# A change to a kernel

A Trainium2 kernel in Tile for eight cores. Each change is traced through the code before it is run; then its result is given, and at the end why.

## The inputs

From the reference program:

~~~python
kernel_name = 'mk_cond_resid_d4_seqx_r8_10d49c'
~~~

The reference program's inputs, by name, type and shape, before any split over the cores:

~~~text
x: bfloat16 [128, 32, 128]
cond_8: bfloat16 [128, 8]
L0_cond_skill_gate: bfloat16 [8, 128, 512]
L0_cond_skill_up: bfloat16 [8, 128, 512]
L0_cond_skill_down: bfloat16 [8, 512, 128]
L0_cond_shared_gate: bfloat16 [128, 512]
L0_cond_shared_up: bfloat16 [128, 512]
L0_cond_shared_down: bfloat16 [512, 128]
L1_cond_W_base: bfloat16 [128, 128]
L1_cond_b_base: bfloat16 [128]
L1_cond_As: bfloat16 [8, 16, 128]
L1_cond_Bs: bfloat16 [8, 128, 16]
L2_cond_weight: bfloat16 [8, 128, 128]
L2_cond_mask: bfloat16 [128, 128]
L2_cond_bias: bfloat16 [128]
L3_cond_W_up: bfloat16 [8, 256, 128]
L3_cond_b_up: bfloat16 [8, 256]
L3_cond_W_gate: bfloat16 [8, 256, 128]
L3_cond_b_gate: bfloat16 [8, 256]
L3_cond_W_down: bfloat16 [8, 128, 256]
L3_cond_b_down: bfloat16 [8, 128]
~~~

## The kernel

This version passes the check below.

~~~python
import concourse.bass as bass
from concourse.libnrt import CoreAddress, get_dma_mask_from_physical, logical_to_physical_core_id
from concourse import mybir
from concourse.dve_ops import TENSOR_MUL_SAT
BF = mybir.dt.bfloat16
F32 = mybir.dt.float32
AF = mybir.ActivationFunctionType
OP = mybir.AluOpType
AX = mybir.AxisListType
ET = mybir.EngineType
E, B = 8, 16
WD_ON_DVE = [2, 3, 13]
Z_ENGINE = "vvpvapvaapvvpavvpavpapvvpvvvpvvv"
ON_ACT = {'x2': [1, 1, 1, 1, 1], 'x3': [1, 1, 1, 1, 1], 'od': [1, 1, 1, 1, 1], 'mine': [1, 1, 1, 1, 1]}
BANKS = {'A': ['pg', 'pg', 'pg', 'pg', 'pg'], 'B': ['sel', 'sel', 'sel', 'sel', 'sel'], 'C': ['pu', 'pu', 'pu', 'pu', 'pu'], 'D': ['pg', 'pg', 'pg', 'pg', 'pg'], 'F': ['sel', 'sel', 'sel', 'sel', 'sel']}
GROUPS = [(0, 4), (4, 4), (8, 3), (11, 3), (14, 2)]
A8 = ("core_a", "core_b", "hbm")
def input_shard_spec():
    return {"x": (A8, None, None), "cond_8": (A8, None), "L3_cond_W_up": (A8, None, None),
            "L3_cond_W_gate": (A8, None, None), "L3_cond_W_down": (A8, None, None)}
def kernel(tc, ins, outs):
    nc = tc.nc
    with tc.sbuf_pool(name="sb", bufs=1) as sb, tc.sbuf_pool(name="wk", bufs=3) as wk, \
            tc.psum_pool(name="ps", bufs=1) as ps:
        body(tc, nc, ins, outs, sb, wk, ps)
def body(tc, nc, ins, outs, sb, wk, ps):
    pe, act, dve, pool, sp = nc.tensor, nc.scalar, nc.vector, nc.gpsimd, nc.sync
    def T(name, shape, dt=BF):
        return sb.tile(shape, dt, name=name)
    def P(name, shape, tag, dt=F32):
        return ps.tile(shape, dt, name=name, tag=tag, bufs={"pg": 3, "pu": 3, "sel": 2}[tag])
    def mm(out, lhsT, rhs, start=True, stop=True, **k):
        pe.matmul(out=out, lhsT=lhsT, rhs=rhs, start=start, stop=stop, **k)
    outer = tc.manual_schedule(engines={ET.PE, ET.SP})
    outer.__enter__()
    region = tc.manual_schedule(engines={ET.DVE, ET.Activation, ET.Pool})
    region.__enter__()
    cond = T("cond", [B, E])
    sp.dma_start(out=cond[:], in_=ins["cond_8"][:, :])
    x = T("x", [128, 4, 128])
    sp.dma_start(out=x[:], in_=ins["x"][:, :, :].rearrange("b (q j) d -> (b q) j d", j=4))
    act.preload_act_table(AF.Gelu_apprx_tanh)
    wb, as_, bs = T("wb", [128, 128]), T("as", [128, 128]), T("bs", [128, E, 16])
    gw, uw, dw = [], [], []
    for n in range(E + 1):
        gw.append(T(f"gw{n}", [128, 512]))
        uw.append(T(f"uw{n}", [128, 512]))
        dw.append(T(f"dw{n}", [128, 4, 128]))
    loads = {}
    def load_expert(n):
        g, u, d = [ins[f"L0_cond_shared_{k}"][:, :] if n == 0 else ins[f"L0_cond_skill_{k}"][n - 1] for k in ("gate", "up", "down")]
        loads["g", n] = sp.dma_start(out=gw[n][:], in_=g)
        loads["u", n] = sp.dma_start(out=uw[n][:], in_=u)
        sp.dma_start(out=dw[n][:], in_=d.rearrange("(p c) d -> p c d", c=4))
    w3u, w3g, w3d = T("w3u", [128, 2, 128]), T("w3g", [128, 2, 128]), T("w3d", [128, 256])
    w2, mk = T("w2", [128, 8, 128]), T("mk", [128, 128])
    sp.dma_start(out=w3u[:], in_=ins["L3_cond_W_up"][0].rearrange("(c h) d -> h c d", c=2))
    sp.dma_start(out=w3g[:], in_=ins["L3_cond_W_gate"][0].rearrange("(c h) d -> h c d", c=2))
    sp.dma_start(out=w3d[:], in_=ins["L3_cond_W_down"][0])
    sp.dma_start(out=bs[:], in_=ins["L1_cond_Bs"][:, :, :].rearrange("e o r -> o e r"))
    sp.dma_start(out=mk[:], in_=ins["L2_cond_mask"][:, :])
    bb, b2, bia = T("bb", [128, 1]), T("b2", [128, 1]), T("bia", [128, 640])
    dve.memset(bia[:], 0.0)
    load_expert(0)
    load_expert(1)
    for e in range(2, 4):
        load_expert(e)
    sp.dma_start(out=w2[:], in_=ins["L2_cond_weight"][:, :, :].rearrange("g (l o) t -> (g l) o t", l=16))
    for e in range(4, E + 1):
        load_expert(e)
    sp.dma_start(out=bb[:], in_=ins["L1_cond_b_base"][:].unsqueeze(1))
    sp.dma_start(out=b2[:], in_=ins["L2_cond_bias"][:].unsqueeze(1))
    sp.dma_start(out=bia[0:E, 0:256], in_=ins["L3_cond_b_up"][:, :])
    sp.dma_start(out=bia[0:E, 256:512], in_=ins["L3_cond_b_gate"][:, :])
    sp.dma_start(out=bia[0:E, 512:640], in_=ins["L3_cond_b_down"][:, :])
    wall, walld = T("wall", [128, 8, 512]), T("walld", [128, 8, 256])
    every = [T(f"every{g}", [16 * n, 8, 256]) for g, (_, n) in enumerate(GROUPS)]
    cctx = tc.collective(replica_groups=[list(range(8))], shared_outs=[wall[:], walld[:]] + [t[:] for t in every], sems=len(GROUPS) + 2)
    cc = cctx.__enter__()
    warm, ones = T("warm", [128, 128]), T("ones", [128, 512])
    od = [T(f"od{g}", [128, 96 + 16 * n]) for g, (_, n) in enumerate(GROUPS)]
    dve.memset(warm[:], 0.0)
    pwarm = P("pwarm", [128, 512], "sel")
    def keep_warm(n, out=pwarm):
        for _ in range(n):
            mm(out[:], warm[:], warm[:].unsqueeze(1).broadcast_to([128, 4, 128]))
    keep_warm(6)
    ident, identf = T("ident", [128, 128]), T("identf", [B, B], F32)
    pool.memset(ident[:], 0.0)
    pool.affine_select(out=ident[:], in_=ident[:], compare_op=OP.not_equal, fill=1.0, base=0, pattern=[[-1, 128]], channel_multiplier=1)
    tri = T("tri", [B, B])
    pool.memset(tri[:], 32.0)
    pool.affine_select(out=tri[:], in_=tri[:], compare_op=OP.is_ge, fill=0.0, base=0, pattern=[[1, B]], channel_multiplier=-1)
    iot = T("iot", [B, E], F32)
    pool.iota(iot[:], pattern=[[1, E]], base=0, channel_multiplier=0, allow_small_or_imprecise_dtypes=True)
    base = T("base", [1, E])
    pool.iota(base[:], pattern=[[512, E]], base=-32, channel_multiplier=0, allow_small_or_imprecise_dtypes=True)
    one, c32 = T("one", [1, B]), T("c32", [B, 1])
    pool.memset(one[:], 1.0)
    pool.memset(c32[:], 32.0)
    idw = T("idw", [B, 2, B], F32)
    for k in range(2):
        pool.tensor_scalar(out=idw[:, k], in0=ident[0:B, 0:B], scalar1=512.0 / (k + 1), scalar2=None, op0=OP.mult)
    pool.tensor_copy(out=identf[:], in_=ident[0:B, 0:B])
    xs = T("xs", [128, E, 512])
    pool.memset(xs[:, :, 0:32], 0.0)
    crep = T("crep", [B, E, 16])
    pool.tensor_copy(out=crep[:], in_=cond[:].unsqueeze(2).broadcast_to([B, E, 16]))
    pool.dma_start(out=wb[:], in_=ins["L1_cond_W_base"][:, :])
    pool.dma_start(out=as_[:], in_=ins["L1_cond_As"][:, :, :].rearrange("e r c -> (e r) c"))
    dl, ohtok = T("dl", [128, 16], F32), T("ohtok", [128, B, 32])
    dve.memset(ohtok[:], 0.0)
    dve.memset(ones[:], 1.0)
    for g, (_, n) in enumerate(GROUPS):
        dve.memset(od[g][:, 32 * n:], 0.0)
    dve.tensor_reduce(out=dl[:], in_=ident[:].rearrange("p (e l) -> p l e", e=E), axis=AX.X, op=OP.add)
    mx, mi = T("mx", [B, E]), T("mi", [B, E], mybir.dt.uint32)
    dve.max(out=mx[:], in_=cond[:])
    dve.max_index(out=mi[:], in_max=mx[:], in_values=cond[:])
    df, th, w12 = T("df", [B, 1], F32), T("th", [B, 1], F32), T("w12", [B, 2], F32)
    mif = T("mif", [B, 2], F32)
    dve.tensor_copy(out=mif[:], in_=mi[:, 0:2])
    dve.tensor_tensor(out=df[:], in0=mx[:, 0:1], in1=mx[:, 1:2], op=OP.subtract)
    oh = T("oh", [B, 2, E])
    dve.tensor_tensor(out=oh[:], in0=iot[:].unsqueeze(1).broadcast_to([B, 2, E]), in1=mif[:].unsqueeze(2).broadcast_to([B, 2, E]), op=OP.is_equal)
    act.activation(out=th[:], in_=df[:], func=AF.Tanh, scale=0.5)
    i16 = ident[0:B, 0:B]
    pcum = P("pcum", [B, E], "sel")
    mm(pcum[:], one[:], base[:], stop=False)
    mm(pcum[:], tri[:], oh[:, 0], start=False, stop=False)
    mm(pcum[:], tri[:], oh[:, 1], start=False)
    xt = T("xt", [128, 512])
    pxt = P("pxt", [128, 4, 128], "pg", BF)
    for j in range(4):
        pe.transpose(out=pxt[:, j], in_=x[:, j, :], identity=ident[:])
    pyc = P("pyc", [128, B], "pu")
    mm(pyc[:], crep[:].rearrange("b e l -> b (e l)"), i16)
    yc, yb, yc2 = T("yc", [128, B], F32), T("yb", [128, 16, B]), T("yc2", [128, B], F32)
    act.copy(out=xt[:].rearrange("p (q j) -> p j q", j=4), in_=pxt[:])
    act.copy(out=yc[:], in_=pyc[:])
    posf, junk = T("posf", [B, 2], F32), T("junk", [B, 2, E], F32)
    for k in range(2):
        dve.scalar_tensor_tensor(out=junk[:, k], in0=pcum[:], scalar=1.0, in1=oh[:, k], op0=OP.mult, op1=OP.mult, accum_out=posf[:, k:k + 1])
    prow = P("prow", [1, 72], "sel")
    mm(prow[:, 40:72], mif[:, 0:1], idw[:].rearrange("p k b -> p (k b)"))
    mm(prow[:, 32:40], c32[:], oh[:, 0], stop=False)
    mm(prow[:, 32:40], c32[:], oh[:, 1], start=False)
    for k in range(2):
        mm(prow[:, B * k:B * k + B], posf[:, k:k + 1], identf[:])
    dve.tensor_scalar(out=w12[:, 0:1], in0=th[:], scalar1=0.5, scalar2=0.5, op0=OP.mult, op1=OP.add)
    dve.tensor_scalar(out=w12[:, 1:2], in0=th[:], scalar1=-0.5, scalar2=0.5, op0=OP.mult, op1=OP.add)
    whl = T("whl", [B, 2, 2])
    dve.tensor_copy(out=whl[:, 0], in_=w12[:])
    dve.tensor_tensor(out=whl[:, 1], in0=w12[:], in1=whl[:, 0], op=OP.subtract)
    idx = T("idx", [1, 72], mybir.dt.int32)
    dve.tensor_copy(out=idx[:, 0:32], in_=prow[:, 0:32])
    dve.tensor_scalar(out=idx[:, 32:40], in0=prow[:, 32:40], scalar1=32.0, scalar2=None, op0=OP.max)
    dve.tensor_copy(out=idx[:, 40:72], in_=prow[:, 40:72])
    pw = P("pw", [128, 3, B], "sel")
    for k in range(2):
        for q in range(2):
            mm(pw[:, k], whl[:, q, k:k + 1].broadcast_to([B, 128]), i16, start=q == 0, stop=q == 1)
    mm(pw[0:E, 2], oh[:, 0], i16)
    p3 = P("p3", [128, 8, 128], "pu", BF)
    for c in range(2):
        pe.transpose(out=p3[:, c], in_=w3u[:, c], identity=ident[:])
        pe.transpose(out=p3[:, 2 + c], in_=w3g[:, c], identity=ident[:])
        pe.transpose(out=p3[:, 4 + c], in_=w3d[:, 128 * c:128 * c + 128], identity=ident[:])
    pe.transpose(out=p3[:, 6], in_=bs[:].rearrange("p e r -> p (e r)"), identity=ident[:])
    pe.transpose(out=p3[:, 7], in_=mk[:], identity=ident[:])
    mine3, mine3d, bsT, mkt = T("mine3", [128, 512]), T("mine3d", [128, 256]), T("bsT", [128, 128]), T("mkt", [128, 16, 8])
    act.copy(out=mine3[:], in_=p3[:, 0:4])
    act.copy(out=bsT[:], in_=p3[:, 6])
    def regs(engine, lo, hi, top):
        return nc.values_load_multi_w_load_instructions(idx[0:1, lo:hi], engines=[engine], min_val=0, max_val=top,
                                                        skip_runtime_bounds_check_because="slots and counts are computed above and bounded by 8 regions of 512 columns")[1]
    posv, posa, posp = regs(ET.DVE, 0, 32, 4064), regs(ET.Activation, 0, 32, 4064), regs(ET.Pool, 0, 32, 4064)
    region.__exit__(None, None, None)
    xsf = xs[:].rearrange("p e n -> p (e n)")
    moves = []
    for j in range(32):
        k, b = divmod(j, B)
        src = xt[:, 32 * b:32 * b + 32]
        n = (0, 2, 0, 1, 2, 0, 1, 2, 0, 0, 2)[j % 11]
        m = (dve.tensor_copy, act.copy, pool.tensor_copy)[n](out=xsf[:, bass.ds((posv, posa, posp)[n][j], 32)], in_=src)
        for o in moves:
            tc.declare_no_dep(m.ins, o.ins, reason="no two slots overlap")
        moves.append(m)
    region = tc.manual_schedule(engines={ET.DVE, ET.Activation, ET.Pool})
    region.__enter__()
    pool.tensor_tensor(out=wb[:], in0=wb[:], in1=ident[:], op=OP.add)
    pool.tensor_scalar(out=yc2[:], in0=yc[:], scalar1=2.0, scalar2=None, op0=OP.mult)
    pool.tensor_tensor(out=yb[:], in0=yc[:].unsqueeze(1).broadcast_to([128, 16, B]), in1=dl[:].unsqueeze(2).broadcast_to([128, 16, B]), op=OP.mult)
    bbf = T("bbf", [128, 2], F32)
    shp = {}
    def shapes(nm, et, eng):
        n = regs(et, 32, 40, 512)
        shp[nm] = [eng.shape_register(e) for e in range(E)]
        for h in range(2):
            eng.move_shape(shp[nm][4 * h:4 * h + 4], [[(1, v)] for v in n[4 * h:4 * h + 4]])
    shapes("pe", ET.PE, pe)
    dve.tensor_copy(out=mine3d[:], in_=p3[:, 4:6])
    dve.tensor_copy(out=mkt[:].rearrange("p l o -> p (l o)"), in_=p3[:, 7])
    shapes("dve", ET.DVE, dve)
    bsy = T("bsy", [128, B, 128])
    for q in range(4):
        pool.tensor_tensor(out=bsy[:, 4 * q:4 * q + 4], in0=bsT[:].unsqueeze(1).broadcast_to([128, 4, 128]),
                           in1=yc2[:, 4 * q:4 * q + 4].unsqueeze(2).broadcast_to([128, 4, 128]), op=OP.mult)
    cc.remote_dma_broadcast_einops(wall[:], mine3[:], remote_sem=cc.sems[-1], repeat="R p f -> S p R f")
    tc.add_manual_dep(cc.last_trigger.ins, loads["u", 3].ins.name, mybir.DependencyInfo(mybir.DependencyClass.Sync, mybir.DependencyReason.DATA), reason="weights that are used earlier come first")
    wk12, xb = T("wk12", [128, 2, B], F32), T("xb", [128, 512])
    m2t, lt = T("m2t", [128, B, 16, 8]), T("lt", [128, B, 128])
    pieces = {}
    def l_piece(q):
        p = pieces["l", q] = P("pl", [128, 4, 128], "sel")
        mm(p[:], wb[:], ident[:].unsqueeze(1).broadcast_to([128, 4, 128]), stop=False)
        mm(p[:], as_[:], bsy[:, 4 * q:4 * q + 4], start=False)
    def l_out(q):
        act.copy(out=lt[:, 4 * q:4 * q + 4], in_=pieces["l", q][:])
    def m2_piece(q):
        p = pieces["m", q] = P("psel", [128, 2, 16, B], "sel")
        for k in range(2):
            mm(p[:, k], w2[:, 2 * q + k, :], yb[:])
    def m2_out(q):
        dve.tensor_tensor(out=m2t[:, :, :, 2 * q:2 * q + 2].rearrange("p b l o -> p o l b"), in0=pieces["m", q][:],
                          in1=mkt[:, :, 2 * q:2 * q + 2].rearrange("p l o -> p o l").unsqueeze(3).broadcast_to([128, 2, 16, B]), op=OP.mult)
    wsu, wsd = [T(f"wsu{b}", [128, 512]) for b in range(B)], [T(f"wsd{b}", [128, 256]) for b in range(B)]
    ei = {}
    def ws_begin():
        cc.wait_inc(cc.sems[-1], 16, acquire=[wall[:]])
        ei[0], ei[1] = regs(ET.Pool, 40, 56, 3584), regs(ET.DVE, 40, 56, 3584)
    def wsd_begin():
        cc.wait_inc(cc.sems[-2], 16, acquire=[walld[:]])
        ei[2] = regs(ET.Pool, 56, 72, 1792)
    def ws(b):
        on_dve = b % 4 == 3
        (dve if on_dve else pool).tensor_copy(out=wsu[b][:], in_=wall[:].rearrange("p r f -> p (r f)")[:, bass.ds(ei[on_dve][b], 512)])
    def wsd_copy(b):
        on_dve = False
        (dve if on_dve else pool).tensor_copy(out=wsd[b][:], in_=walld[:].rearrange("p r f -> p (r f)")[:, bass.ds(ei[2 + on_dve][b], 256)])
    def send_d():
        cc.remote_dma_broadcast_einops(walld[:], mine3d[:], remote_sem=cc.sems[-2], repeat="R p f -> S p R f")
        tc.add_manual_dep(cc.last_trigger.ins, loads["g", E - 1].ins.name, mybir.DependencyInfo(mybir.DependencyClass.Sync, mybir.DependencyReason.DATA), reason="the experts' weights come first")
    ohs = T("ohs", [E, B])
    def small_out():
        act.copy(out=wk12[:], in_=pw[:, 0:2])
        act.copy(out=ohs[:], in_=pw[0:E, 2])
        pool.tensor_copy(out=ohtok[0:E], in_=ohs[:].unsqueeze(2).broadcast_to([E, B, 32]))
    def small_late():
        pool.tensor_copy(out=bbf[:, 0:1], in_=bb[:])
        pool.tensor_copy(out=bbf[:, 1:2], in_=b2[:])
    ys = T("ys", [128, E * 512])
    hx, py, pgs, pus, ges = {}, {}, {}, {}, {}
    def down(i):
        n, c = divmod(i, 4)
        if c == 0:
            py[n] = P("py", [128, 512], "sel")
            if n == 0:
                mm(py[0][:], ident[:], xt[:], stop=False)
        if n == 0:
            mm(py[0][:], dw[0][:, c, :], hx.pop(i)[:], start=False, stop=c == 3)
            return
        r = shp["pe"][n - 1]
        mm(py[n][:].shape_from_register(r), dw[n][:, c, :], hx.pop(i)[:].shape_from_register(r), start=c == 0, stop=c == 3)
    def y_out(n):
        if n == 0:
            act.copy(out=xb[:], in_=py[0][:])
            return
        d, a, y = shp["dve"][n - 1], shp["act"][n - 1], ys[:, 512 * (n - 1):512 * n]
        if n == E:
            dve.custom_op(TENSOR_MUL_SAT, out=y.shape_from_register(d), in0=ones[:].shape_from_register(d), in1=py[n][:].shape_from_register(d), s0=3.3e38, s1=-3.3e38)
        else:
            act.activation(out=y.shape_from_register(a), in_=py[n][:].shape_from_register(a), func=AF.Copy)
    def first(w, p, i):
        n, c = divmod(i, 4)
        if n == 0:
            return mm(p[:], w[0][:, c::4], xt[:])
        r = shp["pe"][n - 1]
        g = pe.matmul(out=p[:].shape_from_register(r), lhsT=w[n][:, c::4], rhs=xs[:, n - 1].shape_from_register(r), start=True, stop=True)
        if i == 4 and w is gw:
            for m in moves:
                tc.add_manual_dep(g.ins, m.ins.name, mybir.DependencyInfo(mybir.DependencyClass.Sync, mybir.DependencyReason.DATA), reason="all slots are filled")
    def gate(i):
        pgs[i] = P("pg", [128, 512], "pg")
        first(gw, pgs[i], i)
    def up(i):
        pus[i] = P("pu", [128, 512], "pu")
        first(uw, pus[i], i)
    def gelu(i):
        ges[i] = wk.tile([128, 512], BF, name="gx", bufs=10)
        if i < 4:
            act.activation(out=ges[i][:], in_=pgs.pop(i)[:], func=AF.Gelu_apprx_tanh)
        else:
            a = shp["act"][i // 4 - 1]
            act.activation(out=ges[i][:].shape_from_register(a), in_=pgs.pop(i)[:].shape_from_register(a), func=AF.Gelu_apprx_tanh)
        if i == 3:
            shapes("act", ET.Activation, act)
    def prod(i):
        hx[i] = wk.tile([128, 512], BF, name="hx", bufs=16)
        if i < 4:
            dve.tensor_tensor(out=hx[i][:], in0=ges.pop(i)[:], in1=pus.pop(i)[:], op=OP.mult)
        else:
            d = shp["dve"][i // 4 - 1]
            dve.custom_op(TENSOR_MUL_SAT, out=hx[i][:].shape_from_register(d), in0=ges.pop(i)[:].shape_from_register(d),
                          in1=pus.pop(i)[:].shape_from_register(d), s0=3.3e38, s1=-3.3e38)
    def ws_dve(q):
        if q == 0:
            ws_begin()
            for b in range(B):
                if b % 4 != 3:
                    ws(b)
            send_d()
            small_late()
        ws(4 * q + 3)
    kinds = {"g": gate, "u": up, "G": gelu, "H": prod, "d": down, "Y": y_out, "l": l_piece, "L": l_out, "m": m2_piece, "M": m2_out,
             "w": ws_dve, "s": lambda q: small_out()}
    script = ("g0 g1 g2 u0 G0 u1 G1 u2 H0 G2 g3 H1 g4 s0 u3 G3 g5 d0 H2 G4 G5 g6 u4 g7 H3 d1 G6 G7 g8 u5 d2 G8 H4 g9 H5 u6 g10 G9 d3 H6 G10 u7 g11 u8 l0 H7 Y0 H8 G11 "
              "g12 u9 L0 g13 u10 H9 m0 H10 g14 u11 G12 u12 M0 G13 l1 G14 H11 g15 g16 L1 H12 u13 g17 d4 H13 d5 u14 d6 u15 H14 G15 d7 u16 G16 m1 H15 G17 g18 H16 Y1 g19 "
              "u17 G18 u18 M1 l2 G19 H17 u19 L2 H18 m2 H19 M2 m3 g20 g21 g22 M3 u20 G20 u21 u22 G21 l3 G22 H20 g23 H21 g24 L3 g25 d8 H22 u23 d9 d10 u24 w0 d11 G23 "
              "u25 w1 G24 d12 d13 H23 G25 d14 g26 H24 d15 Y2 g27 G26 g28 H25 u26 G27 d16 u27 H26 G28 d17 g29 u28 H27 Y3 g30 d18 G29 g31 H28 u29 G30 d19 d20 H29 G31 "
              "u30 d21 g32 H30 Y4 g33 u31 g34 G32 d22 H31 d23 G33 u32 u33 G34 d24 H32 g35 d25 Y5 u34 H33 d26 G35 d27 H34 u35 d28 Y6 d29 H35 d30 d31 d32 w2 Y7 d33 d34 "
              "d35 w3 Y8")
    for w in script.split():
        kinds[w[0]](int(w[1:]))
    wsd_begin()
    act.preload_act_table(AF.Silu)
    n_g = len(GROUPS)
    ei[3] = regs(ET.DVE, 56, 72, 1792)
    z, x2, x3 = T("z", [128, B, 2, 32]), T("x2", [128, B, 32]), T("x3", [128, B, 32])
    s3, h3 = ([T(f"{m}{g}", [128, 2, 32 * n]) for g, (_, n) in enumerate(GROUPS)] for m in ("s3_", "h3_"))
    mine = [T(f"mine{g}", [16 * n, 256]) for g, (_, n) in enumerate(GROUPS)]
    def junk(n):
        keep_warm(n, P("junk_ps", [128, 512], "sel"))
    def scaled(i):
        b, k = divmod(i, 2)
        out, w, at = z[:, b, k], wk12[:, k, b:b + 1], B * k + b
        if Z_ENGINE[i] == "v":
            dve.tensor_scalar(out=out, in0=ys[:, bass.ds(posv[at], 32)], scalar1=w, scalar2=None, op0=OP.mult)
        elif Z_ENGINE[i] == "a":
            act.activation(out=out, in_=ys[:, bass.ds(posa[at], 32)], func=AF.Copy, scale=w)
        else:
            pool.tensor_tensor(out=out, in0=ys[:, bass.ds(posp[at], 32)], in1=w.broadcast_to([128, 32]), op=OP.mult)
    def wd(b):
        v = b in WD_ON_DVE
        (dve if v else pool).tensor_copy(out=wsd[b][:], in_=walld[:].rearrange("p r f -> p (r f)")[:, bass.ds(ei[2 + v][b], 256)])
    def add_bias(kind, g, out, in_, col):
        if ON_ACT[kind][g]:
            act.activation(out=out, in_=in_, func=AF.Identity, bias=bbf[:, col:col + 1])
        else:
            dve.tensor_scalar(out=out, in0=in_, scalar1=bbf[:, col:col + 1], scalar2=None, op0=OP.add)
    def copy(kind, g):
        return act.copy if ON_ACT[kind][g] else dve.tensor_copy
    class Tail:
        def __init__(self, g):
            self.g, (self.b0, self.n) = g, GROUPS[g]
            self.bs_ = range(self.b0, self.b0 + self.n)
            self.s = slice(self.b0, self.b0 + self.n)
            self.oh = ohtok[:, self.s].rearrange("p b n -> p (b n)")
        def bank(self, name, shape, w):
            return P(f"{name}_{self.g}", shape, BANKS[w][self.g])
        def bx(self):
            self.p2 = self.bank("p2", [128, self.n, 32], "A")
            for j, b in enumerate(self.bs_):
                mm(self.p2[:, j], lt[:, b], xb[:, 32 * b:32 * b + 32], start=j == 0, stop=False, skip_group_check=True)
        def bs(self):
            for j, b in enumerate(self.bs_):
                for k in range(2):
                    mm(self.p2[:, j], lt[:, b], z[:, b, k], start=False, stop=j == self.n - 1 and k == 1, skip_group_check=True)
        def x2(self):
            add_bias("x2", self.g, x2[:, self.s], self.p2[:], 0)
        def x3m(self):
            self.p3 = self.bank("p3", [128, self.n, 32], "B")
            mm(self.p3[:], ident[:], x2[:, self.s], stop=False, skip_group_check=True)
            for j, b in enumerate(self.bs_):
                mm(self.p3[:, j], m2t[:, b].rearrange("p l o -> p (l o)"), x2[:, b], start=False, stop=j == self.n - 1, skip_group_check=True)
        def x3(self):
            add_bias("x3", self.g, x3[:, self.s], self.p3[:], 1)
        def bias(self):
            self.pgu = self.bank("pgu", [128, 4, 128], "C")[:, :, 0:32 * self.n]
            for c in range(4):
                mm(self.pgu[:, c], bia[:, 128 * c:128 * c + 128], self.oh, start=c == 0, stop=False, skip_group_check=True)
        def up(self):
            for c in range(4):
                for j, b in enumerate(self.bs_):
                    mm(self.pgu[:, c, 32 * j:32 * j + 32], wsu[b][:, 128 * c:128 * c + 128], x3[:, b], start=False, stop=c == 3 and j == self.n - 1, skip_group_check=True)
        def silu(self):
            act.activation(out=s3[self.g][:], in_=self.pgu[:, 0:2], func=AF.Silu)
        def h(self):
            dve.tensor_tensor(out=h3[self.g][:], in0=s3[self.g][:], in1=self.pgu[:, 2:4], op=OP.mult)
        def down(self):
            self.pd = self.bank("pd", [128, self.n, 32], "D")
            mm(self.pd[:], ident[:], x3[:, self.s], start=True, stop=False, skip_group_check=True)
            mm(self.pd[:], bia[:, 512:640], self.oh, start=False, stop=False, skip_group_check=True)
            for j, b in enumerate(self.bs_):
                for c in range(2):
                    mm(self.pd[:, j], wsd[b][:, 128 * c:128 * c + 128], h3[self.g][:, c, 32 * j:32 * j + 32], start=False, stop=j == self.n - 1 and c == 1, skip_group_check=True)
        def od(self):
            copy("od", self.g)(out=od[self.g][:, 0:32 * self.n].rearrange("p (t m) -> p t m", t=2), in_=self.pd[:].rearrange("p b (n t) -> p t (b n)", t=2))
        def pf(self):
            m = 16 * self.n
            self.pf_ = self.bank("pf", [96, 256], "F")
            for t in range(2):
                mm(self.pf_[:, 128 * t:128 * t + 128], od[self.g][:, m * t:m * t + 96], ident[:])
        def mine(self):
            copy("mine", self.g)(out=mine[self.g][:], in_=self.pf_[0:16 * self.n])
    tails = [Tail(g) for g in range(n_g)]
    script = ("bx:1 wd:15 bx:2 bx:0 bias:1 wd:8 z:0 z:10 bias:2 z:1 z:2 z:4 bias:0 z:3 z:5 z:7 z:6 z:9 junk:2 z:14 z:8 z:15 z:12 bs:0 z:13 z:11 z:19 z:18 z:20 z:21 "
              "z:25 bs:1 x2:0 z:26 z:16 z:29 z:17 z:28 z:30 x3m:0 z:31 x2:1 z:24 z:23 bs:2 wd:7 wd:3 x3:0 wd:2 bx:4 x3m:1 wd:13 wd:0 x2:2 bs:4 z:22 up:0 z:27 x3:1 "
              "wd:1 x2:4 x3m:2 wd:5 up:1 silu:0 wd:6 x3:2 bx:3 bs:3 h:0 silu:1 wd:10 x3m:4 up:2 x2:3 wd:4 h:1 down:0 x3:4 wd:14 silu:2 x3m:3 down:1 od:0 wd:9 h:2 "
              "x3:3 bias:3 wd:12 od:1 pf:0 up:3 wd:11 mine:0 down:2 silu:3 pf:1 bias:4 od:2 up:4 h:3 mine:1 pf:2 silu:4 down:3 mine:2 h:4 od:3 down:4 pf:3 od:4 "
              "mine:3 pf:4 mine:4")
    for w in script.split():
        f, g = w.split(":")
        if f in ("z", "wd", "junk"):
            {"z": scaled, "wd": wd, "junk": junk}[f](int(g))
        else:
            getattr(tails[int(g)], f)()
    region.__exit__(None, None, None)
    outer.__exit__(None, None, None)
    o = outs[0][:, :, :].rearrange("(r b) (n t) d -> b n r (t d)", r=8, t=2)
    for arm in tc.SwitchCoreId([ET.Pool, ET.SP], n=128):
        chip = arm.logical - arm.logical % 8
        phys = [logical_to_physical_core_id(chip + r, arm.node_id_4) for r in range(8)]
        me, peer = phys[arm.logical % 8], CoreAddress.from_physical(phys[0])
        mask = get_dma_mask_from_physical(me, phys[0])
        for g in range(n_g):
            if arm.logical % 8 == 0:
                pool.tensor_copy(out=every[g][:, 0], in_=mine[g][:])
                continue
            cc.remote_dma(every[g][:, arm.logical % 8], mine[g][:], remote_sem=cc.sems[g], pid=peer.pnc, routing_id=peer.rid, dma_engine_mask=mask)
        if arm.logical % 8 == 0:
            total = sum(bin(get_dma_mask_from_physical(p, phys[0])).count("1") for p in phys[1:])
            for g, (b0, n) in enumerate(GROUPS):
                cc.wait_inc(cc.sems[g], total, acquire=[every[g][:]])
                for lo, hi in ((0, n),) if n < 4 else ((0, 2), (2, n)):
                    sp.dma_start(out=o[b0 + lo:b0 + hi].rearrange("b n r f -> (b n) r f"), in_=every[g][16 * lo:16 * hi])
    cctx.__exit__(None, None, None)
~~~

## The check

Each version is built for the chip and then run in the instruction-level simulator with its race detector on. The run must end, and the outputs must be finite and agree with the reference within bounds. A version can fail by a data race, a semaphore race, a deadlock, NaN or inf, wrong values, a read of memory that it has not written, or a refusal by the build. The simulator fills memory that was never written with NaN and refuses most reads of bytes that still belong to an earlier tile. Tile gives a tile its slot at its first write; tiles of one tag take their slots in the order in which the code first writes them, while other ready work may be reordered; a deadlock over slots is found when the kernel is built. The race detector takes semaphore waits and drains, with what follows from them, as order. Queue order serves between TensorE's matmuls and transposes, except in the row-tile case below; on another engine it does not order a compute instruction's write after an earlier compute instruction's read, whatever the distance. It also counts as data races, when nothing orders them, two engines on one PSUM bank and 32-partition quadrant, reads included; two matmuls from different row tiles of one tiling mode into one bank and quadrant; and two Pool instructions in which different Q7 cores both read or both write the same 16 partitions, the cores being counted from each operand's start partition. A wait on an engine's compute instruction covers its earlier compute instructions. Most reads of SBUF or PSUM bytes last written under another tensor's name are refused, padding included.

## Change 1, to the kernel above

~~~diff
--- before.py
+++ after.py
@@ -9,11 +9,11 @@
 AX = mybir.AxisListType
 ET = mybir.EngineType
 E, B = 8, 16
-WD_ON_DVE = [2, 3, 13]
-Z_ENGINE = "vvpvapvaapvvpavvpavpapvvpvvvpvvv"
-ON_ACT = {'x2': [1, 1, 1, 1, 1], 'x3': [1, 1, 1, 1, 1], 'od': [1, 1, 1, 1, 1], 'mine': [1, 1, 1, 1, 1]}
-BANKS = {'A': ['pg', 'pg', 'pg', 'pg', 'pg'], 'B': ['sel', 'sel', 'sel', 'sel', 'sel'], 'C': ['pu', 'pu', 'pu', 'pu', 'pu'], 'D': ['pg', 'pg', 'pg', 'pg', 'pg'], 'F': ['sel', 'sel', 'sel', 'sel', 'sel']}
-GROUPS = [(0, 4), (4, 4), (8, 3), (11, 3), (14, 2)]
+WD_ON_DVE = [0, 4, 10, 12, 14]
+Z_ENGINE = "vavavpvvpvapvpvavpvappapavpvppvv"
+ON_ACT = {'x2': [1, 0, 0, 0, 0], 'x3': [1, 1, 1, 1, 1], 'od': [1, 0, 1, 0, 1], 'mine': [1, 1, 1, 1, 1]}
+BANKS = {'A': ['sel', 'pu', 'pu', 'sel', 'sel'], 'B': ['pu', 'pu', 'pu', 'pu', 'pu'], 'C': ['pg', 'pg', 'sel', 'pg', 'pg'], 'D': ['pg', 'pu', 'pu', 'pu', 'pu'], 'F': ['sel', 'sel', 'sel', 'sel', 'sel']}
+GROUPS = [(0, 3), (3, 4), (7, 3), (10, 3), (13, 3)]
 A8 = ("core_a", "core_b", "hbm")
 def input_shard_spec():
     return {"x": (A8, None, None), "cond_8": (A8, None), "L3_cond_W_up": (A8, None, None),
@@ -404,10 +404,10 @@
         def mine(self):
             copy("mine", self.g)(out=mine[self.g][:], in_=self.pf_[0:16 * self.n])
     tails = [Tail(g) for g in range(n_g)]
-    script = ("bx:1 wd:15 bx:2 bx:0 bias:1 wd:8 z:0 z:10 bias:2 z:1 z:2 z:4 bias:0 z:3 z:5 z:7 z:6 z:9 junk:2 z:14 z:8 z:15 z:12 bs:0 z:13 z:11 z:19 z:18 z:20 z:21 "
-              "z:25 bs:1 x2:0 z:26 z:16 z:29 z:17 z:28 z:30 x3m:0 z:31 x2:1 z:24 z:23 bs:2 wd:7 wd:3 x3:0 wd:2 bx:4 x3m:1 wd:13 wd:0 x2:2 bs:4 z:22 up:0 z:27 x3:1 "
-              "wd:1 x2:4 x3m:2 wd:5 up:1 silu:0 wd:6 x3:2 bx:3 bs:3 h:0 silu:1 wd:10 x3m:4 up:2 x2:3 wd:4 h:1 down:0 x3:4 wd:14 silu:2 x3m:3 down:1 od:0 wd:9 h:2 "
-              "x3:3 bias:3 wd:12 od:1 pf:0 up:3 wd:11 mine:0 down:2 silu:3 pf:1 bias:4 od:2 up:4 h:3 mine:1 pf:2 silu:4 down:3 mine:2 h:4 od:3 down:4 pf:3 od:4 "
+    script = ("bx:0 wd:1 bx:1 bias:0 wd:2 bx:2 z:4 bias:1 z:0 z:6 z:5 z:1 bx:3 z:2 bias:3 z:11 z:3 z:7 z:13 junk:2 z:9 z:10 z:12 z:8 bs:0 z:19 z:14 z:20 z:16 z:15 "
+              "bs:1 z:17 z:18 x2:0 z:25 z:21 z:27 z:22 bs:2 z:23 x2:1 z:24 x3m:0 z:26 bx:4 wd:0 wd:5 x2:2 x3m:1 x3:0 bs:3 z:31 z:28 wd:4 x3m:2 x3:1 z:29 z:30 up:0 "
+              "x2:3 wd:6 x3:2 up:1 wd:10 silu:0 wd:12 wd:9 wd:14 bs:4 wd:3 h:0 x3m:3 silu:1 bias:2 x2:4 wd:7 x3:3 up:2 h:1 down:0 wd:11 silu:2 x3m:4 wd:13 down:1 "
+              "od:0 x3:4 h:2 wd:8 up:3 od:1 pf:0 wd:15 bias:4 silu:3 pf:1 mine:0 up:4 h:3 mine:1 down:2 silu:4 down:3 od:2 h:4 pf:2 od:3 down:4 mine:2 pf:3 od:4 "
               "mine:3 pf:4 mine:4")
     for w in script.split():
         f, g = w.split(":")
~~~

### Trace

1. The hunks, in order.
 - `WD_ON_DVE` becomes `[0, 4, 10, 12, 14]`: moves `wsd[b]` copies between DVE and Pool, with register lists `ei[2]` and `ei[3]`.
 - `Z_ENGINE`: reassigns the 32 writes of `z` among DVE, Activation and Pool.
 - `ON_ACT`: moves `x2` for groups 1 to 4 and `od` for groups 1 and 3 to DVE.
 - `BANKS`: A goes to sel, pu, pu, sel, sel; B to pu; C to pg, pg, sel, pg, pg; D to pg, pu, pu, pu, pu; F stays in sel.
 - `GROUPS`: sizes become 3, 4, 3, 3, 3, which changes the shapes of `od`, `mine`, `every`, `s3`, `h3`.
 - The tail `script` is rewritten: the issue order on PE, DVE, Activation and Pool.

2. `WD_ON_DVE`. Does each engine hold the registers it uses? `wd` picks `ei[2 + v]`. `ei[2] = regs(ET.Pool, 56, 72, 1792)` is set in `wsd_begin`, and `ei[3] = regs(ET.DVE, 56, 72, 1792)` before the tails. Both engines read `walld` after the wait with `acquire=[walld[:]]`. The script's wd items are 1, 2, 0, 5, 4, 6, 10, 12, 9, 14, 3, 7, 11, 13, 8, 15: all sixteen, once each. Both engines may copy SBUF to SBUF. This closes.

3. `Z_ENGINE`. The string has 10 + 10 + 10 + 2 = 32 letters, all v, a or p. Registers `posv`, `posa`, `posp` exist for all 32 positions. Sources are `ys` and `wk12`, both SBUF, so Pool is legal. The z items in the script are 4, 0, 6, 5, 1, 2, 11, 3, 7, 13, 9, 10, 12, 8, 19, 14, 20, 16, 15, 17, 18, 25, 21, 27, 22, 23, 24, 26, 31, 28, 29, 30: 32 distinct values.
 Does each `bs` find its z written earlier in the code? Group 0 needs z 0 to 5, all before `bs:0`. Group 1 (b 3 to 6) needs 6 to 13, all before `bs:1`. Group 2 (b 7 to 9) needs 14 to 19, the last being z:17 and z:18, before `bs:2`. Group 3 needs 20 to 25, the last being z:24, before `bs:3`. Group 4 needs 26 to 31, the last being z:30, before `bs:4`. This closes.

4. `ON_ACT`. `add_bias` on DVE is a `tensor_scalar` with one PSUM tensor input and the pointer scalar `bbf[:, col:col + 1]` in SBUF. The Trainium skill's PSUM page limits VectorE to one PSUM tensor input and excludes pointer scalars from that count. `od` on DVE is a `tensor_copy` from PSUM to SBUF. Both are legal.

5. `GROUPS`. The starts 0, 3, 7, 10, 13 with sizes 3, 4, 3, 3, 3 cover 16. For n = 3, `od` is 96 + 48 = 144 wide. `pf` reads 0 to 96, then 48 to 144. The memset covers 96 to 144 and `od` writes 0 to 96. For n = 4 the width is 160 and the second read is 64 to 160. `mine` reads 48 or 64 of the 96 rows. The store for n = 4 splits into (0, 2) and (2, 4); n = 3 goes whole. `p2` of group 1 is 4 x 32 x 4 = 512 bytes, within a bank; `pgu` is 4 x 128 x 4 = 2048 bytes, exactly one bank. `every` still totals 256 partition rows in five tiles, each 8 x 256 x 2 = 4096 bytes per partition, unchanged. This closes.

6. `BANKS` with the script, tag pg (3 slots). First writes: C0 at `bias:0`, C1 at `bias:1`, C3 at `bias:3`: three live. The next is D0 at `down:0`; C0 is last read by `h:0`, which precedes it. Then C4 at `bias:4`: C1 is released by `h:1`, which comes earlier. No trouble here.

7. Tag pu (3 slots). A1 at `bx:1`, A2 at `bx:2`, B0 at `x3m:0`: three live. B1 at `x3m:1` follows `x2:1` and `x2:2`, which end A1 and A2. B2 at `x3m:2` takes the other one. B3 at `x3m:3` follows `x3:0`, `x3:1` and `x3:2`. B4 at `x3m:4` and D1 at `down:1` find slots that those reads freed; `x3:3` also frees B3. D2, D3 and D4 follow `od:1`, `x3:4` and later reads. This closes.

8. Tag sel (2 slots, `bufs={"pg": 3, "pu": 3, "sel": 2}[tag]`). Before the tails the last sel tiles are py[7] and py[8], ended by `Y7` and `Y8`, with no dependence on the tail. The tail's first writes in code order:
 - `bx:0` writes A0, the first slot.
 - `bx:3` writes A3, the second slot.
 - `junk:2` runs `keep_warm(n, P("junk_ps", [128, 512], "sel"))`: a third sel tile.
 Which sel tile is finished by then? A0 is `self.p2` of group 0. It is written again by `bs:0` (`mm(self.p2[:, j], lt[:, b], z[:, b, k], start=False, ...)`) and read by `x2:0`. A3 is written again by `bs:3` and read by `x2:3`. The script reads `bx:0 ... bx:3 z:2 bias:3 z:11 z:3 z:7 z:13 junk:2 z:9 z:10 z:12 z:8 bs:0 ... x2:0`. Both lie behind `junk:2`.

9. Can PE step over the junk matmuls to reach `bs:0`? The tail lies inside `outer = tc.manual_schedule(engines={ET.PE, ET.SP})`, closed only after the tail loop, so PE keeps the written order by the sense of that call; its body is not printed. On that order PE's queue is A0, A1, C0, A2, C1, A3, C3, junk, `bs:0`. Junk waits for a release of A0 or A3. A0's release waits for `x2:0`, that waits for `bs:0`, and `bs:0` stands behind junk on PE. A3's release waits for `bs:3`, later still. That is a cycle.
 Could junk have met the same in the passing code? There A was pg, C was pu, and sel held only B and F; before `junk:2` no tail tile had been put in sel, so junk took a slot freed by py. The change to sel for A0 and A3 is what fills it.

10. The rest of sel, for completeness: A4 at `bx:4` follows `x2:0`; C2 at `bias:2` follows `x2:3`; F0 at `pf:0` follows `x2:4` and `h:2`. With junk apart, two slots suffice everywhere. Only the junk tile exceeds the count.

11. Weighing. Steps 2 to 7 show legal operands, complete coverage and enough pg and pu slots. Step 8 gives three live sel tiles for two slots, and step 9 puts the only releases behind the waiting matmul on the same in-order engine. This does not depend on timing, and a slot deadlock is found when the kernel is built, before anything in the simulator can show. The remaining doubt is whether the manual schedule would let `bs:0` pass junk on PE, which the name and use of the call speak against. The forecast is a deadlock over the sel slots at `junk:2`.

Verdict before the run: it deadlocks (chance of passing: 5 in 100).

### Result

The version deadlocked.

~~~text
concourse.bass_interp.DeadlockException: Deadlock detected!
Tile junk_ps_1264 (needed by I-1265, InstMatmult from kernel.py::33) is waiting for a slot of tag 'sel' of pool 'ps' (bufs=2); all of that tag's slots are held by p2_0_1220, p2_3_1250.
If the tiles on a line above must be live at the same time, raise bufs= for their tag or give some of them another tag.
Core 0, ins I-1266, InstMatmult from kernel.py::33 deadlocked waiting for instruction I-1265, InstMatmult from kernel.py::33 to start in instruction I-1266
Core 0, ins I-1271, InstMatmult from kernel.py::33 deadlocked waiting for instruction I-1266, InstMatmult from kernel.py::33 to start in instruction I-1271
Core 0, ins I-1276, InstMatmult from kernel.py::33 deadlocked waiting for instruction I-1272, InstMatmult from concourse/kernels/
~~~

## Trying a fix

Steps 8 and 9 found this: junk_ps_1264, needed by I-1265, is the third sel tile, and p2_0_1220 and p2_3_1250 are A0 and A3 holding both slots (bufs=2). The new `BANKS` row A and script set it off. Tag pu has a free third slot there. The message is cut.

~~~diff
--- before.py
+++ after.py
@@ -331,5 +331,5 @@
     mine = [T(f"mine{g}", [16 * n, 256]) for g, (_, n) in enumerate(GROUPS)]
     def junk(n):
-        keep_warm(n, P("junk_ps", [128, 512], "sel"))
+        keep_warm(n, P("junk_ps", [128, 512], "pu"))
     def scaled(i):
         b, k = divmod(i, 2)
~~~

At `junk:2` tag pu holds only A1 and A2, so junk takes the third slot and nobody reads it. B0 at `x3m:0` comes after the junk matmuls on PE, and `x2:1` has freed A1 as well. In sel, A4 follows `x2:0`, C2 follows `x2:3`, and F0 and F1 follow `x2:4` and `h:2`. The junk tile is one bank as before, so no space is added. A second fault hidden by the build stop remains the small risk. Chance of passing: 88 in 100.

The patched version passed the check.

The run confirms that with the junk tile in `pu` the build gets past the slot wait and no second fault shows in the check; the patched version was not run on a chip. The patch cures the fault for the check, keeps the whole change and its script apart from the junk tile's tag, and uses the spare `pu` slot for the junk matmuls, before `x3m:0` needs one. Moving `junk:2` ahead of `bx:3` should also free the order.

## Why change 1 failed

By the rule given under the check, a tile takes its slot at its first write, and a deadlock over slots is found at build. A slot wait can end only if nothing that the release depends on stands behind it on the same in-order engine. Before the change no tail tile held `sel` ahead of `junk:2`: A lay in `pg` and C in `pu`, so the slots given up by `py` were free.

On a chip. The build stops while the instructions are being ordered, so no program exists and nothing reaches a chip.

The trace in hindsight. Step 8 decided it by counting the warm-up tile among the first writes of `sel`, and step 9 closed the cycle through PE's order.

Step 9 rested on left-out lines, the body of `tc.manual_schedule`, and step 11 kept that as its open doubt. The result bears the order out: I-1271 waits for I-1266. By its number, I-1271 is likely the first matmul of `bs:0`, since four `z` items stand between the junk matmuls and `bs:0`.

Step 10's finding that two slots suffice apart from junk fits the patched version, which passes with `BANKS` and the script unchanged and only the junk tile's tag altered. Step 7's count for `pu` left a third slot unused until `x3m:0`, and that is the slot the junk tile now takes. Its "three live" at `x3m:0` is one too many in code order, since `x2:1` ends A1 before it; the conclusion that three slots suffice stands.

To carry over. When a change moves accumulators to another PSUM tag or reorders the script, list that tag's first writes in order, warm-up tiles included. Check that, for each tile that must wait for a slot, some release depends on nothing that stands behind the tile's first write on the same in-order engine.
